# A change to a kernel

A Trainium2 kernel in raw Bass. Each change is traced through the code before it is run; then its result is given, and at the end why.

## The inputs

The reference program's inputs, by name, type and shape:

~~~text
L0_attn_hidden: float32 [4, 1024, 256]
L0_attn_Wq: float32 [256, 256]
L0_attn_Wk: float32 [256, 256]
L0_attn_Wv: float32 [256, 256]
L0_attn_Wo: float32 [256, 256]
L0_ffn_gate_w: float32 [8, 256]
L0_ffn_lb_bias: float32 [8]
L0_ffn_expert_gate_w: float32 [8, 128, 256]
L0_ffn_expert_up_w: float32 [8, 128, 256]
L0_ffn_expert_down_w: float32 [8, 256, 128]
L0_ffn_shared_gate_w: float32 [256, 256]
L0_ffn_shared_up_w: float32 [256, 256]
L0_ffn_shared_down_w: float32 [256, 256]
~~~

## The kernel

This version passes the check below. Parts that the changes do not touch are left out, as marked.

~~~python
from contextlib import ExitStack
import concourse.bass as bass
from concourse import mybir
F32 = mybir.dt.float32
F32R = mybir.dt.float32r
I32 = mybir.dt.int32
BF16 = mybir.dt.bfloat16
ALU = mybir.AluOpType
ACT = mybir.ActivationFunctionType
AX = mybir.AxisListType
P = 128
D = 256
KT = D // P
H, HD = 16, 16
WIN = 64
GT = 256
TPG = GT // P
BPG = GT // WIN
HPT = P // HD
QH = HPT // 2
E = 8
EI = 128
MASKED = -1.0e30
EPS = 1e-5
K = 2
ZR = D + 2
def expert_tiles(T):
    return -(-((K * T + E * (P - 1)) // P) // 8) * 8
def constants(T):
    at, c = {}, 0
    for name, n in (("token", T // P), ("before", P), ("region", E), ("expert", E), ("lower", E * E),
                    ("upto", E * E), ("tile_rows", T // P), ("tile", expert_tiles(T)), ("choice", K), ("quad", HPT // 2), ("index", 1)):
        at[name] = (c, n)
        c += n
    return at, c
def layer(nc, x, wqkvo, wgate, bias, wffn, identity, consts, out):
    T = x.shape[0]
    NT = T // P
    NG = T // GT
    GPB = 1024 // GT
    XC = 8
    NS = wffn.shape[1] - E
    NTS = expert_tiles(T)
    REGION = T + P
    GA = 5
    NU = 3
    NW = E + NS
    at, NCONST = constants(T)
    with ExitStack() as ctx:
        def sb(name, shape, dt=F32):
            return ctx.enter_context(nc.sbuf_tensor(name, shape, dt))
        def sem(name):
            return ctx.enter_context(nc.semaphore(name))
        def f(ap):
            return ap.bitcast(F32)
# ... lines 56 to 74 left out
        oT = sb("oT", [P, 2, 2, BPG, WIN], F32R)
        z = sb("z", [P, GPB, TPG, ZR])
        zT = sb("zT", [P, 2, KT, GT], F32R)
        graw = sb("graw", [P, KT, E])
# ... lines 79 to 93 left out
        before = sb("before", [P, P], BF16)
# ... lines 95 to 102 left out
        slots = sb("slots", [P, TPG, E])
        slot = sb("slot", [P, GPB, K, TPG], I32)
        fill = sb("fill", [P, ZR])
        fill_at = sb("fill_at", [P, E], I32)
# ... lines 107 to 114 left out
        ps = ctx.enter_context(nc.psum_tensor("ps", [P, 8, 512], F32))
        S = [ps[:, 2 * i:2 * i + 2, :] for i in range(2)]
# ... lines 117 to 125 left out
        NY = len(ya)
# ... lines 127 to 134 left out
        def const(name):
            return cst[:, at[name][0]:at[name][0] + at[name][1]]
# ... lines 137 to 142 left out
        PV, RT, BANK_A, BANK_B = 4, 5, 6, 7
# ... lines 144 to 170 left out
        s_halo = sem("key_halo_copied")
        s_S, s_R, s_RT = sem("scores_in_psum"), sem("block_maxima"), sem("maxima_transposed")
        s_nm, s_nh, s_nl = sem("neg_max"), sem("neg_max_hi"), sem("neg_max_lo")
        s_mr = [sem("mrow_loaded_0"), sem("mrow_loaded_1")]
# ... lines 175 to 184 left out
        s_rk, s_cum, s_sl, s_ix, s_sc = (sem("ranking_step"), sem("places_in_psum"), sem("places_copied"),
                                         sem("slots_ready"), [sem(f"rows_scattered_{i}") for i in range(GPB)])
        s_dg, s_tb, s_dw, s_wb = (sem("table_columns"), sem("table_in_psum"), sem("weight_column"), sem("tile_weights_in_psum"))
        s_wD = sem("shared_down_weights_loaded")
# ... lines 189 to 202 left out
        s_hf = sem("hidden_ready")
        s_yd, s_acc, s_out = sem("ffn_out_in_psum"), sem("rows_accumulated"), sem("out_stored")
        z_slots = nc.dram_tensor("z_slots", (E * REGION + P, ZR), F32, kind="Internal").ap()
        y_rows = nc.dram_tensor("y_rows", (K * T, D), F32, kind="Internal").ap()
        zT_dram = nc.dram_tensor("zT_scratch", (NG, P, 2 * KT * GT), F32, kind="Internal").ap()
        def wait_apart(eng, s, value):
            if not isinstance(value, int):
                value = eng.to_reg(value)
                eng.wait_ge(s_w, 16)
            eng.wait_ge(s, value)
        def after(eng, s, value):
            if not isinstance(value, int) or value > 0:
                eng.wait_ge(s, value)
        def weights_at(w):
            return (w + E) % NW
        def sweep(eng, step, prologue, epilogue):
            prologue()
            for g in range(NG):
                step(g, g // GPB, g % GPB, g % 2, min(g, 3), min(NG - 1 - g, 2))
            epilogue()
        def sweep_tiles(eng, tile, begin=None):
            def eight(q, first, last):
                if begin:
                    begin(q)
                for m in range(8):
                    tile(q, m, first, last)
            for q in range(NTS // 8):
                eight(q, q == 0, q == NTS // 8 - 1)
        def later(q, m, d):
            return 8 * q + m + d, q + (m + d) // 8, (m + d) % 8
        XPC = NT // XC
        with nc.Block() as block:
            @block.sync
            def _(eng):
                xv = x.rearrange("(t p) d -> p t d", p=P)
                eng.dma_start(xs[:, 0:TPG, :], xv[:, 0:TPG, :]).then_inc(s_x0, 16)
                eng.dma_start(wraw[:, 0:1024], wqkvo[:, 0:1024]).then_inc(s_w, 16)
                eng.dma_start(identf[:, :], identity).then_inc(s_id, 16)
                eng.dma_start(xs[:, TPG:XPC, :], xv[:, TPG:XPC, :]).then_inc(s_x[0], 16)
                eng.dma_start(cst[:, :], consts).then_inc(s_const, 16)
                eng.dma_start(wraw[:, 1024:2048], wqkvo[:, 1024:2048]).then_inc(s_w2, 16)
                eng.dma_start(graw[:, :, :], wgate).then_inc(s_const, 16)
                eng.dma_start(biasb[:, :], bias.partition_broadcast(P)).then_inc(s_const, 16)
                def load_x(i):
                    eng.dma_start(xs[:, i * XPC:(i + 1) * XPC, :],
                                  xv[:, i * XPC:(i + 1) * XPC, :]).then_inc(s_x[i], 16)
                load_x(1)
                eng.wait_ge(s_w2, 16)
                for i in range(2, XC):
                    load_x(i)
                def load_weights(w):
                    after(eng, s_wFl, 2 * (w - 1))
                    eng.dma_start(wraw_of[:, w % 2, :], wffn[:, weights_at(w), :]).then_inc(s_wf[w % 2], 16)
                load_weights(0)
                load_weights(1)
                eng.dma_start(wD[:, :, :], wffn[:, E:E + NS, 4 * P:6 * P]).then_inc(s_wD, 16)
                def load_mrow(b, pb):
                    for part, ready in enumerate((s_nh, s_nl)):
                        eng.wait_ge(ready, b + 1)
                        eng.dma_start(shift[32 * part:P:64, pb, :].rearrange("m (a c) -> m a c", c=32),
                                      negs[32 * part:32 * part + 32, pb, :]).then_inc(s_mr[pb], 16)
                def store_zt(G):
                    eng.wait_ge(s_zTl, G + 1)
                    eng.wait_ge(s_zTh, G + 1)
                    dst = zT_dram[G] if isinstance(G, int) else zT_dram[bass.ds(G, 1), :, :].rearrange("o p c -> p (o c)")
                    eng.dma_start(dst, f(zT[:, :, :, :]).rearrange("p a k c -> p (a k c)")).then_inc(s_zst, 16)
                def step(g, turn, place, par, old, ahead):
                    for n in range(BPG):
                        if ahead or n < BPG - 1:
                            load_mrow(BPG * g + n + 1, (n + 1) % 2)
                        if n == 1 and 4 <= g < NW + 2:
                            load_weights(g - 2)
                        if n == 1 and old >= 2:
                            store_zt(g - 2)
                def prologue():
                    eng.wait_ge(s_pad, 1)
                    load_mrow(0, 0)
                def epilogue():
                    eng.wait_ge(s_S, BPG * NG)
                    eng.wait_ge(s_zst, 32)
                    for g in range(2):
                        eng.dma_start(f(zt_of[g][0]), zT_dram[g].rearrange("p (a k c) -> p a k c", a=2, k=KT)
                                      ).then_inc(zt_of[g][1], 16)
                    store_zt(NG - 2)
                    store_zt(NG - 1)
                    eng.wait_ge(s_zst, 16 * NG)
                sweep(eng, step, prologue, epilogue)
                eng.wait_ge(s_setup, 1)
                eng.wait_ge(s_fo, 1)
                fill_regs = [eng.alloc_register(f"fill_{e}") for e in range(E)]
                eng.load(fill_regs, fill_at[0:1, :])
                for e in range(E):
                    row = eng.snap(fill_regs[e], min_val=0, max_val=E * REGION - P)
                    eng.dma_start(z_slots[bass.ds(row, P), :], fill[:, :]).then_inc(s_fill, 16)
                eng.dma_start(z_slots[E * REGION:E * REGION + P, :], fill[:, :]).then_inc(s_fill, 16)
                eng.wait_ge(s_fill, 16 * (E + 1))
                for c in range(GPB):
                    eng.wait_ge(s_sc[c], 64 * NG // GPB)
                eng.wait_ge(s_tab, 1)
                row_regs = [eng.alloc_register(f"row_{m}") for m in range(8)]
                def rows_of(q):
                    eng.load(row_regs, tile_row[0:1, bass.ds(8 * q, 8)])
                def load_rows(q8, m8, first, last):
                    t, q, m = later(q8, m8, 0)
                    row = eng.snap(row_regs[m8], min_val=0, max_val=E * REGION)
                    after(eng, s_T, t - 7)
                    after(eng, s_ds, t - 7)
                    eng.dma_start(zin[:, m, :], z_slots[bass.ds(row, P), :]).then_inc(s_zin[m], 16)
                sweep_tiles(eng, load_rows, rows_of)
                yv = y_rows.rearrange("(t p j) d -> p t (j d)", p=P, j=K)
                ov = out.rearrange("(t p) d -> p t d", p=P)
                def load_experts_rows(g):
                    eng.dma_start(ya[g % NY].rearrange("p j t d -> p t j d").rearrange("p t j d -> p t (j d)"),
                                  yv[:, TPG * g:TPG * (g + 1), :]).then_inc(s_ya[g % NY], 16)
                for m in range(8):
                    eng.wait_ge(s_ysc[m], 16 * (NTS // 8))
                for g in range(NY):
                    load_experts_rows(g)
                for g in range(NG):
                    eng.wait_ge(s_cb, g + 1)
                    if g + NY < NG:
                        load_experts_rows(g + NY)
                    eng.dma_start(ov[:, TPG * g:TPG * (g + 1), :], xs[:, TPG * g:TPG * (g + 1), :]).then_inc(s_out, 16)
                eng.wait_ge(s_out, 16 * NG)
            @block.gpsimd
            def _(eng):
                count = [0]
                def chain(ins):
                    count[0] += 1
                    ins.then_inc(s_pool, 1)
                    eng.wait_ge(s_pool, count[0])
                chain(eng.memset(mhalf[:, :], -0.5))
                chain(eng.memset(epsb[:, :], EPS))
                chain(eng.memset(minus1[:, :], -1.0))
                def rstd_of(which, value):
                    eng.wait_ge(s_st[which], TPG * value)
                    if which == 0:
                        after(eng, s_yz[0], TPG * (value - 1))
                        eng.tensor_tensor(minus_mean[:, 0, :], mv[:, 0, :, 0], minus1[:, :], ALU.mult).then_inc(s_mm, 1)
                    eng.tensor_tensor(rstd[:, which, :], mv[:, which, :, 1], epsb[:, :], ALU.add).then_inc(s_ve[which], 1)
                    eng.wait_ge(s_ve[which], value)
                    eng.tensor_tensor(rstd[:, which, :], rstd[:, which, :], mhalf[:, :], ALU.pow).then_inc(s_rs[which], 1)
                    if which == 0:
                        eng.wait_ge(s_rs[0], value)
                        eng.wait_ge(s_mm, value)
                        eng.tensor_tensor(minus_mean[:, 1, :], minus_mean[:, 0, :], rstd[:, 0, :], ALU.mult).then_inc(s_sh, 1)
                eng.memset(shift[:, :, :], 0.0).then_inc(s_pad, 1)
                eng.memset(rmax[:, :, :], 0.0).then_inc(s_pad, 1)
                chain(eng.memset(maskf[:, :], 0.0))
                for lo in (0, 64):
                    for c, q, base in ((0, 1, -1), (64, -1, 0)):
                        sl = maskf[lo:lo + 64, c:c + 64]
                        chain(eng.affine_select(out=sl, in_=sl, compare_op=ALU.is_ge, fill=MASKED, base=base,
                                                pattern=[[q, WIN]], channel_multiplier=-q))
                chain(eng.tensor_copy(window_mask[:, :], maskf[:, :]))
                chain(eng.memset(maskf[:, 0:64], MASKED))
                chain(eng.tensor_copy(mask_first[:, :], maskf[:, :]))
                rstd_of(0, 1)
                eng.wait_ge(s_id, 16)
                eng.tensor_copy(identb[:, :], identf[:, :]).then_inc(s_masks, 1)
                eng.memset(onesb[:, :], 1.0).then_inc(s_masks, 1)
                chain(eng.memset(onesf[:, :], 1.0))
                rstd_of(0, 2)
                eng.wait_ge(s_const, 48)
                chain(eng.tensor_copy(before[:, :], const("before")))
                chain(eng.memset(fill[:, 0:D], 0.0))
                chain(eng.memset(fill[:, D:D + 1], 1.0 * K * T))
                chain(eng.memset(fill[:, D + 1:D + 2], -1.0))
                eng.memset(seen[:, :], 0.0).then_inc(s_setup, 1)
                eng.wait_ge(s_setup, 1)
                def places(G, c):
                    eng.wait_ge(s_rk, 8 * (G + 1))
                    eng.tensor_tensor(picked[:, K, :, :], chosen[:, G % 2, 0, :, :],
                                      const("expert").unsqueeze(1).to_broadcast([P, TPG, E]), ALU.mult).then_inc(s_pl, 1)
                    eng.wait_ge(s_sl, G + 1)
                    eng.tensor_tensor(picked[:, 0:K, :, :], slots[:, :, :].unsqueeze(1).to_broadcast([P, K, TPG, E]),
                                      chosen[:, G % 2, :, :, :], ALU.mult).then_inc(s_pl, 1)
                    eng.tensor_tensor(seen[:, :], seen[:, :], sel[:, TPG * G, :], ALU.add).then_inc(s_pl, 1)
                    eng.wait_ge(s_pl, 8 * G + 3)
                    eng.tensor_tensor(seen[:, :], seen[:, :], sel[:, TPG * G + 1, :], ALU.add).then_inc(s_pl, 1)
                    for n, w in ((5, 4), (6, 2), (7, 1)):
                        eng.tensor_tensor(picked[:, :, :, 0:w], picked[:, :, :, 0:w], picked[:, :, :, w:2 * w],
                                          ALU.add).then_inc(s_pl, 1)
                        eng.wait_ge(s_pl, 8 * G + n)
                    eng.tensor_copy(slot[:, c, :, :], picked[:, 0:K, :, 0]).then_inc(s_ix, 1)
                    eng.tensor_copy(z[:, c, :, D + 1], picked[:, K, :, 0]).then_inc(s_pl, 1)
                def scatter(G, c, pairs=range(TPG * K)):
                    if 0 in pairs:
                        eng.wait_ge(s_pl, 8 * (G + 1))
                        eng.wait_ge(s_ix, G + 1)
                    for n in pairs:
                        t, j = n // K, n % K
                        eng.indirect_dma_start(z_slots, bass.IndirectOffsetOnAxis(ap=slot[:, c, j, t:t + 1], axis=0),
                                               z[:, c, t, :], None, bounds_check=E * REGION - 1,
                                               oob_is_err=False).then_inc(s_sc[c], 16)
                def step(g, turn, place, par, old, ahead):
                    if g and g + 2 < NG:
                        rstd_of(0, g + 3)
                    if g >= GPB:
                        places(g - GPB, place)
                        scatter(g - GPB, place, (0, 1))
                    if not ahead:
                        scatter(g - GPB, place, (2, 3))
                        places(g - 3, (place + 1) % GPB)
                    if old:
                        if g > GPB:
                            eng.wait_ge(s_sc[(g - 1) % GPB], 64 * ((g - 1) // GPB))
                        rstd_of(1, g)
                    if g >= GPB and ahead:
                        scatter(g - GPB, place, (2, 3))
                def prologue():
                    rstd_of(0, 3)
                def epilogue():
                    scatter(NG - 4, 0)
                    places(NG - 3, 1)
                    scatter(NG - 3, 1)
                    eng.wait_ge(s_sc[(NG - 1) % GPB], 64 * ((NG - 1) // GPB))
                    rstd_of(1, NG)
                    places(NG - 2, 2)
                    scatter(NG - 2, 2)
                    places(NG - 1, 3)
                    scatter(NG - 1, 3)
                sweep(eng, step, prologue, epilogue)
                def rows_out(q8, m8, first, last):
                    t, q, m = later(q8, m8, 0)
                    wait_apart(eng, s_y1, t + 1)
                    wait_apart(eng, s_ds, t + 1)
                    eng.indirect_dma_start(y_rows, bass.IndirectOffsetOnAxis(ap=dest[:, m:m + 1], axis=0),
                                           yo[:, m, :], None, bounds_check=K * T - 1, oob_is_err=False
                                           ).then_inc(s_ysc[m], 16)
                sweep_tiles(eng, rows_out)
                for g in range(NG):
                    rows = ya[g % NY]
                    eng.wait_ge(s_ya[g % NY], 16 * (g // NY + 1))
                    eng.tensor_tensor(rows[:, 0, :, :], rows[:, 0, :, :], rows[:, 1, :, :], ALU.add).then_inc(s_yy, 1)
            @block.tensor
            def _(eng):
                def product(out, lhsT, rhs, start, stop, skip=False):
                    for n, (a, b) in enumerate(((0, 0), (0, 1), (1, 0))):
                        mm = eng.matmul(out, lhsT(a), rhs(b), start=start and n == 0,
                                        stop=stop and n == 2, skip_group_check=skip)
                    return mm
                def bank(n):
                    return ps[:, n, :].rearrange("p (a c) -> p a c", a=2)
                def transposes(src, out_bank, s_done):
                    for k in range(KT):
                        for t in range(TPG):
                            mm = eng.transpose(bank(out_bank)[:, k, t * P:(t + 1) * P],
                                               src[:, t, k * P:(k + 1) * P], identf[:, :])
                    mm.then_inc(s_done, 1)
                def yT_of(G):
                    eng.wait_ge(s_yz[0], TPG * (G + 1))
                    transposes(y, BANK_A, s_yTp)
                def q_of(G, chunks=range(KT), ks=range(KT)):
                    if 0 in chunks and 0 in ks:
                        eng.wait_ge(s_yTl, G + 1)
                    for m in chunks:
                        for k in ks:
                            mm = product(bank(BANK_A)[:, m, :], lambda a: wA[:, a, 0, k, m * P:(m + 1) * P],
                                         lambda b: yT[:, b, k, :], k == 0, k == KT - 1)
                    if KT - 1 in chunks:
                        mm.then_inc(s_qp, 1)
                def k_of(G, chunks=range(KT), ks=range(KT), to=BANK_A):
                    if 0 in chunks and 0 in ks and to == BANK_A:
                        eng.wait_ge(s_qs, G + 1)
                    for m in chunks:
                        for k in ks:
                            mm = product(bank(to)[:, m, :], lambda a: wA[:, a, 1, k, m * P:(m + 1) * P],
                                         lambda b: yT[:, b, k, :],
                                         k == 0, k == KT - 1)
                    if KT - 1 in chunks:
                        mm.then_inc(s_kp, 1)
                def v_of(G, tiles=range(TPG), ks=range(KT), read=s_k):
                    if 0 in tiles and 0 in ks:
                        eng.wait_ge(read, G + 1)
                    for t in tiles:
                        for k in ks:
                            mm = product(bank(BANK_A)[:, t, :], lambda a: yT[:, a, k, t * P:(t + 1) * P],
                                         lambda b: wA[:, b, 2, k, :], k == 0, k == KT - 1)
                    if TPG - 1 in tiles:
                        mm.then_inc(s_vp, 1)
                def scores_of(b, par, n, mask):
                    rows = [slice(64 * c, 64 * c + 64) for c in range(2)]
                    for c in range(2):
                        eng.matmul(S[n % 2][:, c, :].rearrange("p (h q) -> p h q", q=WIN), mask[rows[c], :],
                                   identb[rows[c], 64 * c:64 * c + 64].unsqueeze(1).to_broadcast([64, HPT, WIN]),
                                   start=True, stop=False)
                    for m in range(KT):
                        for c in range(2):
                            mm = eng.matmul(S[n % 2][:, c, m * QH * WIN:(m + 1) * QH * WIN],
                                            kT[rows[c], par, m, n:n + 2, :].rearrange("p a c -> p (a c)"),
                                            bd[rows[c], par, m, n, :, :].rearrange("p h q -> p (h q)"),
                                            start=False, stop=m == KT - 1)
                    mm.then_inc(s_S, 1)
                def maxima_T(b, n):
                    eng.wait_ge(s_R, b + 1)
                    if n is not None:
                        eng.wait_ge(s_nm, b)
                    eng.transpose(ps[:, RT, 0:P], rmax[:, (n or 0) % 2, :], identf[:, :]).then_inc(s_RT, 1)
                def shift_of(b, g, n):
                    eng.wait_ge(s_mr[n % 2], 32 * (2 * g + n // 2 + 1))
                    for c in range(2):
                        mm = eng.matmul(S[n % 2][:, c, :], onesb[64 * c:64 * c + 64, :], shift[64 * c:64 * c + 64, n % 2, :],
                                        start=False, stop=True, skip_group_check=True)
                    mm.then_inc(s_M, 1)
                def pv_of(b, par, n, wait):
                    eng.wait_ge(s_P, b + 1)
                    if wait:
                        eng.wait_ge(s_oTl, b)
                    v = (vm, vt)[n % 2]
                    for r in range(2 * KT):
                        for i in range(4):
                            h = HPT * (r % 2) + 4 * (r // 2) + i
                            mm = eng.matmul(pv[32 * i:32 * i + 32, r, :], v[:, par, n // 2, h, :],
                                            probs[:, n % 2, h * WIN:(h + 1) * WIN], start=True, stop=True)
                    mm.then_inc(s_pv, 1)
                def pvT_of(b):
                    eng.wait_ge(s_pvc, b + 1)
                    for c in range(KT):
                        mm = eng.transpose(ps[:, PV, (KT + c) * P:(KT + c + 1) * P], pvs[:, c * P:(c + 1) * P],
                                           identf[:, :])
                    mm.then_inc(s_pvT, 1)
                def oT_of(b):
                    eng.wait_ge(s_o, b + 1)
                    eng.transpose(o_T, o[:, :], identf[:, :]).then_inc(s_oTp, 1)
                def wo_of(G, tiles=range(TPG)):
                    if 0 in tiles:
                        eng.wait_ge(s_oTl, BPG * (G + 1))
                        after(eng, s_zTl, G)
                    for t in tiles:
                        for c in range(2):
                            mm = product(bank(BANK_B)[:, t, :], lambda a: oT[:, a, c, 2 * t:2 * t + 2, :].rearrange("p b q -> p (b q)"),
                                         lambda b: wA[:, b, 3, c, :], c == 0, c == 1)
                        mm.then_inc(s_wo, 1)
                def zT_of(G, c):
                    eng.wait_ge(s_x2, TPG * (G + 1))
                    eng.wait_ge(s_yz[1], TPG * (G + 1))
                    after(eng, s_lg, G)
                    transposes(z[:, c], BANK_B, s_zTp)
                def logits_of(G, tiles=range(TPG)):
                    if 0 in tiles:
                        eng.wait_ge(s_zTl, G + 1)
                    for t in tiles:
                        for k in range(KT):
                            for a in range(2):
                                mm = eng.matmul(ps[:, BANK_B, 16 * t:16 * t + 16], zT[:, a, k, t * P:(t + 1) * P],
                                                wG[:, a, k, :, :].rearrange("p a e -> p (a e)"),
                                                start=(k == 0 and a == 0), stop=(k == KT - 1 and a == 1))
                    if TPG - 1 in tiles:
                        mm.then_inc(s_lgp, 1)
                def places_of(G):
                    eng.wait_ge(s_rk, 8 * (G + 1))
                    after(eng, s_ix, G)
                    one = [sel[:, bass.ds(TPG * G + t, 1), :].rearrange("p o e -> p (o e)") for t in range(TPG)]
                    out = [ps[:, RT, 256 + E * t:256 + E * (t + 1)] for t in range(TPG)]
                    eng.matmul(out[0], before[:, :], one[0], start=True, stop=False)
                    eng.matmul(out[0], onesb[:, :], seen[:, :], start=False, stop=True)
                    eng.matmul(out[1], before[:, :], one[1], start=True, stop=False)
                    eng.matmul(out[1], onesb[:, :], one[0], start=False, stop=False)
                    eng.matmul(out[1], onesb[:, :], seen[:, :], start=False, stop=True).then_inc(s_cum, 1)
                def step(g, turn, place, par, old, ahead):
                    for n in range(BPG):
                        b = BPG * g + n
                        n2, par2 = (n + 1) % BPG, par if n < BPG - 1 else 1 - par
                        if ahead or n < BPG - 1:
                            if n == BPG - 1:
                                eng.wait_ge(s_bd, g + 2)
                                eng.wait_ge(s_k, g + 2)
                                eng.wait_ge(s_halo, g + 1)
                            if old or n:
                                eng.wait_ge(s_P, b)
                            first = n == BPG - 1 and place == GPB - 1
                            scores_of(b + 1, par2, n2, mask_first if first else window_mask)
                        shift_of(b, g, n)
                        if n == 1:
                            eng.wait_ge(s_v, g + 1)
                        if old or n:
                            pv_of(b - 1, 1 - par if n == 0 else par, (n - 1) % BPG, old or n > 1)
                        project = (q_of, k_of, v_of)[n] if ahead and n < BPG - 1 else None
                        if project:
                            project(g + 1, (0,), (0,))
                        if n == 1 and not ahead:
                            logits_of(g - 2)
                        if old == 3 and n == (3 if ahead else 2):
                            places_of(g - 3)
                        if n == 3 and not ahead:
                            places_of(g - 2)
                        if ahead or n < BPG - 1:
                            if n == 0 and old == 3:
                                eng.wait_ge(s_sl, g - 3)
                            maxima_T(b + 1, n2)
                        if project:
                            project(g + 1, (0,), (1,))
                        if n == 3 and ahead and old >= 2:
                            eng.wait_ge(s_x2, TPG * g)
                            logits_of(g - 2, (0,))
                        if old or n:
                            pvT_of(b - 1)
                        if n == 3 and ahead and old >= 2:
                            logits_of(g - 2, (1,))
                        if n == 3 and ahead == 2:
                            eng.wait_ge(s_v, g + 2)
                            yT_of(g + 2)
                        if n == 0 and old >= 2:
                            zT_of(g - 2, (place - 2) % GPB)
                        if project:
                            project(g + 1, (1,))
                        if n == 1 and not ahead:
                            eng.wait_ge(s_lg, g - 1)
                        if n in (1, 2) and old:
# ... lines 613 to 615 left out
                        if n == 3 and not ahead:
                            zT_of(g - 1, (place - 1) % GPB)
                def prologue():
                    eng.wait_ge(s_pad, 1)
                    for i in range(12):
                        eng.matmul(ps[:, 2, :], shift[:, 0, 0:P], shift[:, 1, :], start=True, stop=True)
                    eng.wait_ge(s_id, 16)
                    yT_of(0)
                    eng.wait_ge(s_wAl, 1)
                    q_of(0)
                    eng.wait_ge(s_wAl, 2)
                    k_of(0, to=BANK_B)
                    eng.wait_ge(s_wAl, 3)
                    v_of(0, read=s_qs)
                    eng.wait_ge(s_masks, 2)
                    eng.wait_ge(s_bd, 1)
                    eng.wait_ge(s_bd2, 2)
                    eng.wait_ge(s_k, 1)
                    scores_of(0, 0, 0, mask_first)
                    eng.wait_ge(s_v, 1)
                    yT_of(1)
                    maxima_T(0, None)
                    eng.wait_ge(s_setup, 1)
# ... lines 639 to 659 left out
                def epilogue():
                    pv_of(BPG * NG - 1, 1, BPG - 1, True)
                    pvT_of(BPG * NG - 1)
                    logits_of(NG - 2)
                    oT_of(BPG * NG - 1)
                    eng.wait_ge(s_wFl, 2 * NW)
                    eng.wait_ge(s_wD, 16)
                    gate_up(0, (0,))
                    eng.wait_ge(s_lg, NG - 1)
                    wo_of(NG - 1)
                    gate_up(0, (1,))
                    gate_up(1)
                    places_of(NG - 2)
                    gate_up(2)
                    zT_of(NG - 1, GPB - 1)
                    down(0)
                    gate_up(3, (0,))
                    logits_of(NG - 1)
                    gate_up(3, (1,))
                    down(1)
                    gate_up(4)
                    eng.wait_ge(s_rk, 8 * NG)
                    eng.wait_ge(s_ix, NG - 1)
                    for n, column in enumerate((sel[:, NT - 2, :], sel[:, NT - 1, :], seen[:, :])):
                        mm = eng.matmul(ps[:, RT, 288:288 + E], onesb[:, :], column, start=n == 0, stop=n == 2)
                    mm.then_inc(s_cnt, 1)
                    places_of(NG - 1)
                    down(2)
                    gate_up(5)
                    eng.wait_ge(s_dg, 1)
                    eng.matmul(ps[:, BANK_B, 64:64 + 2 * NTS], onesf[:, :], probs[:, 0, 64:64 + 2 * NTS],
                               start=True, stop=True).then_inc(s_tb, 1)
                    down(3)
                    gate_up(6)
                    down(4)
                    gate_up(7)
                    eng.wait_ge(s_cs, 1)
                    eng.matmul(ps[:, BANK_B, 0:E], onesf[:, :], wsum, start=True, stop=True).then_inc(s_tot, 1)
                    down(5)
                    gate_up(8)
                    eng.wait_ge(s_dw, 1)
                    eng.matmul(ps[:, BANK_B, 256:256 + NTS], onesf[:, :], diag[2], start=True, stop=True).then_inc(s_wb, 1)
                    down(6)
                    gate_up(9)
                    for i in range(7, NS * GA):
                        down(i)
                sweep(eng, step, prologue, epilogue)
                expert_regs = [eng.alloc_register(f"expert_{m}") for m in range(16)]
                def experts_of(q):
                    eng.load(expert_regs[8 * (q % 2):8 * (q % 2) + 8], tile_ei[0:1, bass.ds(8 * q, 8)])
                def weights(e, a, c0, c1):
                    return wF[a][:, bass.ds(e, 1), c0:c1].rearrange("p o c -> p (o c)")
                def rows_T(t, q, m):
                    eng.wait_ge(s_zin[m], 16 * (q + 1))
                    after(eng, s_zl, t - 1)
                    for k in range(KT):
                        mm = eng.transpose(ps[:, 4 + m % 2, k * P:(k + 1) * P], zin[:, m, k * P:(k + 1) * P], identf[:, :])
                    mm.then_inc(s_T, 1)
                def tile_gate_up(t, q, m):
                    e = eng.snap(expert_regs[t % 16], min_val=0, max_val=E - 1)
                    eng.wait_ge(s_zl, t + 1)
                    after(eng, s_h1, t - 1)
                    for k in range(KT):
                        mm = product(ps[:, m % 2, 0:2 * P], lambda a: z1[:, m % 2, a, k * P:(k + 1) * P],
                                     lambda b: weights(e, b, 2 * k * P, 2 * (k + 1) * P), k == 0, k == KT - 1)
                    mm.then_inc(s_g1, 1)
                def hidden_T(t, q, m):
                    eng.wait_ge(s_h1, t + 1)
                    if isinstance(t, int) and t == 1:
                        eng.wait_ge(s_tw, 1)
                    after(eng, s_hTl, t - 1)
                    eng.transpose(ps[:, 6 + m % 2, 0:P], h1[:, m % 2, 1, :], identf[:, :]).then_inc(s_hT, 1)
# ... lines 732 to 764 left out
            def _(eng):
                def flat(ap):
                    return ap.rearrange("p a k c -> p (a k c)")
                def hi_of(dst, src_bank, s_in, s_out, G):
                    eng.wait_ge(s_in, G + 1)
                    eng.copy(dst, ps[:, src_bank, :].rearrange("p (a c) -> p a c", a=2)).then_inc(s_out, 1)
# ... lines 771 to 781 left out
                def q_copy(G):
                    eng.wait_ge(s_qp, G + 1)
                    eng.copy(qs[:, :], ps[:, BANK_A, :]).then_inc(s_qs, 1)
                    eng.wait_ge(s_qs, G + 1)
                def q_by_heads(G, par, heads, last=QH - 1):
                    for h in heads:
                        spread = eng.activation(bd[:, par, :, :, h, :],
                                                qs[:, :].rearrange("p (m n q) -> p m n q", m=KT, n=BPG),
                                                ACT.Copy, scale=const("quad")[:, h:h + 1])
                        if h == last:
                            spread.then_inc(s_bd, 1)
                def k_copy(G, par, at=BANK_A):
                    eng.wait_ge(s_kp, G + 1)
                    eng.copy(kT[:, par, :, 1:BPG + 1, :].rearrange("p k b c -> p k (b c)"),
                             ps[:, at, :].rearrange("p (a c) -> p a c", a=2)).then_inc(s_k, 1)
                def exp_of(b, n, first):
                    eng.wait_ge(s_M, b + 1)
                    if not (first and n < 2):
                        eng.wait_ge(s_pv, b - 1)
                    eng.activation(probs[:, n % 2, :], S[n % 2].rearrange("p a c -> p (a c)"), ACT.Exp,
                                   scale=HD ** -0.5).then_inc(s_P, 1)
                def pv_copy(b):
                    eng.wait_ge(s_pv, b + 1)
                    eng.copy(pvs[:, :], pv.rearrange("p r q -> p (r q)")).then_inc(s_pvc, 1)
                def oT_hi(b, n):
                    eng.wait_ge(s_oTp, b + 1)
                    eng.copy(oT[:, 0, :, n, :], o_T.rearrange("p (c q) -> p c q", c=2)).then_inc(s_oTh, 1)
                def normalise_y(G):
                    eng.wait_ge(s_sh, G + 1)
                    for t in range(TPG):
                        eng.activation(y[:, t, :], xs[:, TPG * G + t, :], ACT.Identity, bias=minus_mean[:, 1, t:t + 1],
                                       scale=rstd[:, 0, t:t + 1]).then_inc(s_yz[0], 1)
                def zT_hi(G, stored):
                    if stored:
                        eng.wait_ge(s_zst, 16 * G)
                    hi_of(zT[:, 0, :, :], BANK_B, s_zTp, s_zTh, G)
                def step(g, turn, place, par, old, ahead):
                    for n in range(BPG):
                        if old == 0 and n == 0:
# ... lines 821 to 854 left out
                def prologue():
                    def weights_hi(w):
                        eng.copy(wA[:, 0, w, :, :].rearrange("p k c -> p (k c)"),
                                 wraw[:, w * 512:(w + 1) * 512]).then_inc(s_wA, 1)
                    eng.wait_ge(s_w, 16)
                    weights_hi(0)
                    hi_of(yT[:, 0, :, :], BANK_A, s_yTp, s_yTh, 0)
                    weights_hi(1)
                    eng.wait_ge(s_w2, 16)
                    weights_hi(2)
                    q_copy(0)
                    eng.wait_ge(s_const, 48)
                    k_copy(0, 0, BANK_B)
                    q_by_heads(0, 0, (0, 1), 1)
                    weights_hi(3)
                    v_copy(0, 0)
                    hi_of(yT[:, 0, :, :], BANK_A, s_yTp, s_yTh, 1)
                def load_zt(i):
                    g = i // NS
                    for n in [n for n in range(g + 1, NG) if zt_order[n] == zt_order[g]][:1]:
                        eng.dma_start(f(zt_of[n][0]), zT_dram[n].rearrange("p (a k c) -> p a k c", a=2, k=KT)
                                      ).then_inc(zt_of[n][1], 16)
                def silu_of(i):
                    eng.wait_ge(s_gu, i + 1)
                    after(eng, s_hf, i - 2)
                    eng.activation(sg[:, i % NU, :], ps[:, unit_banks[i % NU], 0:GT], ACT.Silu).then_inc(s_sg, 1)
                    if i % NS == NS - 1:
                        load_zt(i)
                def epilogue():
                    zT_hi(NG - 2, True)
                    pv_copy(BPG * NG - 1)
                    oT_hi(BPG * NG - 1, BPG - 1)
                    for i in range(3):
                        silu_of(i)
                    zT_hi(NG - 1, True)
                    for i in range(3, 5):
                        silu_of(i)
                    eng.wait_ge(s_rk, 8 * NG)
                    eng.activation(esc, logits[:, :, :], ACT.Sigmoid).then_inc(s_esc, 1)
                    for i in range(5, NS * GA):
                        silu_of(i)
                sweep(eng, step, prologue, epilogue)
                def rows_hi(t, q, m):
                    eng.wait_ge(s_T, t + 1)
                    after(eng, s_g1, t - 1)
                    eng.copy(z1[:, m % 2, 0, :], ps[:, 4 + m % 2, 0:D]).then_inc(s_zh, 1)
# ... lines 901 to 908 left out
                def silu(t, q, m):
                    eng.wait_ge(s_g1, t + 1)
                    after(eng, s_h1, t - 1)
                    eng.activation(h1[:, m % 2, 0, :], ps[:, m % 2, 0:P], ACT.Silu).then_inc(s_s1, 1)
                def hidden_hi(t, q, m):
                    eng.wait_ge(s_hT, t + 1)
                    after(eng, s_d1, t - 1)
                    eng.copy(hT[:, m % 2, 0, :], ps[:, 6 + m % 2, 0:P]).then_inc(s_hTh, 1)
                def scaled(t, q, m):
                    eng.wait_ge(s_d1, t + 1)
                    after(eng, s_ysc[m], 16 * q)
                    w = tile_w[:, t:t + 1] if isinstance(t, int) else tile_w[:, bass.ds(t, 1)]
                    eng.activation(yo[:, m, :], ps[:, 2 + m % 2, 0:D], ACT.Copy, scale=w).then_inc(s_y1, 1)
# ... lines 922 to 936 left out
            def _(eng):
                def lo_of(dst, hi, src_bank, s_in, s_out, G):
                    eng.wait_ge(s_in, G + 1)
                    eng.tensor_tensor(dst, ps[:, src_bank, :].rearrange("p (a c) -> p a c", a=2), f(hi),
                                      ALU.subtract).then_inc(s_out, 1)
# ... lines 942 to 959 left out
                def maxima(b, n):
                    eng.wait_ge(s_S, b + 1)
                    eng.tensor_reduce(rmax[:, n % 2, 0:32], S[n % 2].rearrange("p a (c q) -> p (a c) q", q=32), AX.X,
                                      ALU.max, apply_transpose=True).then_inc(s_R, 1)
# ... lines 964 to 972 left out
                def o_of(b):
                    eng.wait_ge(s_pvT, b + 1)
                    eng.reciprocal(rden[:, :], pvT[:, :, HD]).then_inc(s_rc, 1)
                    eng.wait_ge(s_rc, b + 1)
                    eng.tensor_tensor(o[:, :].rearrange("p (h d) -> p h d", h=HPT), pvT[:, :, 0:HD],
                                      rden[:, :].unsqueeze(2).to_broadcast([P, HPT, HD]), ALU.mult).then_inc(s_o, 1)
                def oT_lo(b, n):
                    eng.wait_ge(s_oTh, b + 1)
                    eng.tensor_tensor(oT[:, 1, :, n, :], o_T.rearrange("p (c q) -> p c q", c=2), f(oT[:, 0, :, n, :]),
                                      ALU.subtract).then_inc(s_oTl, 1)
                def residual(G):
                    eng.wait_ge(s_wo, TPG * (G + 1))
                    for t in range(TPG):
                        xt = xs[:, TPG * G + t, :]
                        eng.tensor_tensor(xt, xt, ps[:, BANK_B, t * D:(t + 1) * D], ALU.add).then_inc(s_x2, 1)
                    eng.wait_ge(s_x2, TPG * (G + 1))
                def split_weights(w, half):
                    eng.wait_ge(s_wFh, w + 1)
                    c = slice(3 * P * half, 3 * P * (half + 1))
                    eng.tensor_tensor(wF[1][:, weights_at(w), c], wraw_of[:, w % 2, c], f(wF[0][:, weights_at(w), c]),
                                      ALU.subtract).then_inc(s_wFl, 1)
                def logits_add(G):
                    eng.wait_ge(s_lgp, G + 1)
                    eng.tensor_reduce(logits[:, bass.ds(TPG * G, TPG), :],
                                      ps[:, BANK_B, 0:32].rearrange("p (t a e) -> p t e a", t=2, a=2), AX.X,
                                      ALU.add).then_inc(s_lg, 1)
                def link(ins, value):
                    ins.then_inc(s_rk, 1)
                    eng.wait_ge(s_rk, value)
# ... lines 1002 to 1022 left out
                def places_copy(G):
                    eng.wait_ge(s_cum, G + 1)
                    after(eng, s_ix, G)
                    eng.tensor_tensor(slots[:, :, :], ps[:, RT, 256:256 + TPG * E].rearrange("p (t e) -> p t e", e=E),
                                      const("region").unsqueeze(1).to_broadcast([P, TPG, E]), ALU.add).then_inc(s_sl, 1)
                def step(g, turn, place, par, old, ahead):
                    for n in range(BPG):
                        b = BPG * g + n
# ... lines 1031 to 1035 left out
                        if n == 0 and old >= 2:
                            normalise(1, g - 2, (place - 2) % GPB)
                        if n == 1 and old == 3:
                            comparisons(g - 3, last=False)
# ... lines 1040 to 1069 left out
                        if n == 3 and not ahead:
                            places_copy(g - 2)
                            normalise(1, g - 1, (place - 1) % GPB)
                        if old or n:
                            oT_lo(b - 1, (n - 1) % BPG)
# ... lines 1075 to 1080 left out
                def prologue():
                    eng.memset(vm[:, :, :, :, 0:HD].rearrange("p a t h d -> p (a t h) d"), 0.0).then_inc(s_v1, 1)
                    for v in (vt, vm):
                        eng.memset(v[:, :, :, :, HD:2 * HD].rearrange("p a t h d -> p (a t h) d"), 1.0).then_inc(s_v1, 1)
                    eng.memset(kT[:, 0, :, 0, :], 0.0).then_inc(s_v1, 1)
                    eng.wait_ge(s_x0, 16)
                    statistics(0, 0)
                    normalise(0, 0)
                    def weights_lo(w):
                        eng.wait_ge(s_wA, w + 1)
                        eng.tensor_tensor(wA[:, 1, w, :, :].rearrange("p k c -> p (k c)"), wraw[:, w * 512:(w + 1) * 512],
                                          f(wA[:, 0, w, :, :]).rearrange("p k c -> p (k c)"), ALU.subtract).then_inc(s_wAl, 1)
                    weights_lo(0)
                    lo_of(yT[:, 1, :, :], yT[:, 0, :, :], BANK_A, s_yTh, s_yTl, 0)
                    weights_lo(1)
                    eng.wait_ge(s_x[0], 16)
                    statistics(0, 1)
                    weights_lo(2)
                    eng.wait_ge(s_qs, 1)
                    eng.wait_ge(s_const, 48)
                    for h in range(2, QH):
                        eng.tensor_scalar(bd[:, 0, :, :, h, :], qs[:, :].rearrange("p (m n q) -> p m n q", m=KT, n=BPG),
                                          const("quad")[:, h:h + 1], None, ALU.mult).then_inc(s_bd2, 1)
                    normalise(0, 1)
                    eng.wait_ge(s_pad, 2)
                    maxima(0, 0)
                    neg_max(0, 0)
                    weights_lo(3)
                    lo_of(yT[:, 1, :, :], yT[:, 0, :, :], BANK_A, s_yTh, s_yTl, 1)
                    eng.wait_ge(s_x[1], 16)
                    statistics(0, 2)
                    eng.memset(f(wG[:, 1, :, 1, :]), 0.0).then_inc(s_wG, 1)
                    eng.tensor_copy(wG[:, 0, :, 0, :], graw[:, :, :]).then_inc(s_wG, 1)
                    eng.tensor_copy(wG[:, 1, :, 0, :], graw[:, :, :]).then_inc(s_wG, 1)
                    eng.wait_ge(s_wG, 3)
                    eng.tensor_tensor(wG[:, 0, :, 1, :], graw[:, :, :], f(wG[:, 0, :, 0, :]), ALU.subtract).then_inc(s_wG, 1)
                def hidden_of(i):
                    eng.wait_ge(s_sg, i + 1)
                    after(eng, s_yd, i - 2)
                    u = i % NU
                    eng.tensor_tensor(hf[:, u, :], sg[:, u, :], ps[:, unit_banks[u], GT:2 * GT], ALU.mult).then_inc(s_hf, 1)
                def accumulate(g):
                    eng.wait_ge(s_yd, NS * (g + 1))
                    xg = xs[:, TPG * g:TPG * (g + 1), :].rearrange("p t d -> p (t d)")
                    eng.tensor_tensor(xg, xg, ps[:, 2 + (g + GA) % 2, :], ALU.add).then_inc(s_acc, 1)
                count = [0]
                def chain(ins):
                    count[0] += 1
                    ins.then_inc(s_rt, 1)
                    eng.wait_ge(s_rt, count[0])
# ... lines 1131 to 1151 left out
                def tile_places():
                    chain(eng.memset(tile_ei[:, :], 0))
                    eng.wait_ge(s_tb, 1)
                    chain(eng.tensor_scalar(tile_row[:, :], ps[:, BANK_B, 64 + NTS:64 + 2 * NTS], 1.0 * E * REGION, None, ALU.min))
                    chain(eng.tensor_scalar(tile_ei[:, 0:NTS], ps[:, BANK_B, 64:64 + NTS], 1.0 * (E - 1), None, ALU.min))
                    chain(eng.tensor_copy(tile_e[:, :], ps[:, BANK_B, 64:64 + NTS]))
                    eng.memset(h1[:, 0, 0, 0:1], 0.0).then_inc(s_tab, 1)
                def token_weights():
                    eng.wait_ge(s_esc, 1)
                    chain(eng.tensor_tensor(esc, esc, sel[:, :, :], ALU.mult))
                    chain(eng.tensor_reduce(token_sum, esc, AX.X, ALU.add))
                def weight_sums():
                    chain(eng.tensor_scalar(token_sum, token_sum, 1e-8, None, ALU.add))
                    chain(eng.reciprocal(token_sum, token_sum))
                    chain(eng.tensor_tensor(esc, esc, token_sum.unsqueeze(2).to_broadcast([P, NT, E]), ALU.mult))
                    eng.tensor_reduce(wsum, esc.rearrange("p t e -> p e t"), AX.X, ALU.add).then_inc(s_cs, 1)
                def mean_weights():
                    eng.wait_ge(s_tot, 1)
                    chain(eng.tensor_scalar(mean_w, tokens, 1.0, None, ALU.max))
                    chain(eng.reciprocal(mean_w, mean_w))
                    chain(eng.tensor_tensor(mean_w, mean_w, ps[:, BANK_B, 0:E], ALU.mult))
                def weight_column():
                    chain(eng.tensor_scalar(fit, const("expert"), e_col, None, ALU.is_equal))
                    chain(eng.tensor_tensor(fit, fit, mean_w, ALU.mult))
                    chain(eng.tensor_reduce(w_col, fit, AX.X, ALU.add))
                    eng.tensor_scalar(diag[2], identf[:, 0:NTS], w_col, None, ALU.mult).then_inc(s_dw, 1)
                def tile_weights():
                    eng.wait_ge(s_wb, 1)
                    eng.tensor_copy(tile_w[:, :], ps[:, BANK_B, 256:256 + NTS]).then_inc(s_tw, 1)
                def epilogue():
                    def zT_lo(G):
                        lo_of(zT[:, 1, :, :], zT[:, 0, :, :], BANK_B, s_zTh, s_zTl, G)
                    zT_lo(NG - 2)
                    o_of(BPG * NG - 1)
                    logits_add(NG - 2)
                    oT_lo(BPG * NG - 1, BPG - 1)
                    comparisons(NG - 2)
                    residual(NG - 1)
                    statistics(1, NG - 1)
                    ranks(NG - 2)
                    hidden_of(0)
                    normalise(1, NG - 1, 3)
                    hidden_of(1)
                    places_copy(NG - 2)
                    zT_lo(NG - 1)
                    hidden_of(2)
                    logits_add(NG - 1)
                    comparisons(NG - 1)
                    ranks(NG - 1)
                    accumulate(0)
                    places_copy(NG - 1)
                    count_tiles()
                    hidden_of(3)
                    tile_table()
                    hidden_of(4)
                    tile_places()
                    hidden_of(5)
                    accumulate(1)
                    token_weights()
                    weight_sums()
                    hidden_of(6)
                    accumulate(2)
                    mean_weights()
                    weight_column()
                    hidden_of(7)
                    hidden_of(8)
                    accumulate(3)
                    tile_weights()
                    hidden_of(9)
                sweep(eng, step, prologue, epilogue)
                def rows_lo(t, q, m):
                    eng.wait_ge(s_zh, t + 1)
                    eng.tensor_tensor(z1[:, m % 2, 1, :], ps[:, 4 + m % 2, 0:D], f(z1[:, m % 2, 0, :]),
                                      ALU.subtract).then_inc(s_zl, 1)
                def hidden(t, q, m):
                    eng.wait_ge(s_s1, t + 1)
                    after(eng, s_hT, t - 1)
                    eng.tensor_tensor(h1[:, m % 2, 1, :], h1[:, m % 2, 0, :], ps[:, m % 2, P:2 * P], ALU.mult).then_inc(s_h1, 1)
                def hidden_lo(t, q, m):
                    eng.wait_ge(s_hTh, t + 1)
                    eng.tensor_tensor(hT[:, m % 2, 1, :], ps[:, 6 + m % 2, 0:P], f(hT[:, m % 2, 0, :]),
                                      ALU.subtract).then_inc(s_hTl, 1)
                def destinations(t, q, m):
                    eng.wait_ge(s_zin[m], 16 * (q + 1))
                    after(eng, s_ysc[m], 16 * q)
                    eng.tensor_scalar(dest[:, m:m + 1], zin[:, m, D + 1:D + 2], tile_e[:, t:t + 1], zin[:, m, D:D + 1],
                                      ALU.not_equal, ALU.add).then_inc(s_ds, 1)
                def tile(q, m, first, last):
                    if not (last and m >= 6):
                        rows_lo(*later(q, m, 2))
                    if not (last and m == 7):
                        hidden(*later(q, m, 1))
                    hidden_lo(*later(q, m, 0))
                    destinations(*later(q, m, 0))
# ... lines 1246 to 1250 left out
                def combined(g):
                    eng.wait_ge(s_yy, g + 1)
                    eng.wait_ge(s_acc, max(g, GA - 1) + 1)
                    eng.tensor_tensor(xs[:, TPG * g:TPG * (g + 1), :], xs[:, TPG * g:TPG * (g + 1), :],
                                      ya[g % NY][:, 0, :, :], ALU.add).then_inc(s_cb, 1)
# ... lines 1256 to 1267 left out
def kernel(**inputs):
# ... lines 1269 to 1272 left out
    def transposed(w):
        return w.T.reshape(KT, P, w.shape[0]).transpose(1, 0, 2)
# ... lines 1275 to 1280 left out
    def expert(gate, up, down):
        return np.concatenate([np.stack([transposed(gate), transposed(up)], 2).reshape(P, -1), down.T], 1)
# ... lines 1283 to 1287 left out
    T = x.shape[0] * x.shape[1]
# ... lines 1289 to 1317 left out
    args = [nc.dram_tensor(k, v.shape, my.dt.from_np(v.dtype), kind="ExternalInput").ap() for k, v in arrays.items()]
    args.append(nc.dram_tensor("out", arrays["x"].shape, my.dt.float32, kind="ExternalOutput").ap())
# ... lines 1320 to 1323 left out
~~~

## The check

Each version is built for the chip and then run in the instruction-level simulator with its race detector on. The run must end, and the outputs must be finite and agree with the reference within bounds. A version can fail by a data race, a semaphore race, a deadlock, NaN or inf, wrong values, a read of memory that it has not written, or a refusal by the build. The simulator fills memory that was never written with NaN and refuses most reads of bytes that still belong to an earlier tile. The race detector takes semaphore waits and drains, with what follows from them, as order. Queue order serves between TensorE's matmuls and transposes, except in the row-tile case below; on another engine it does not order a compute instruction's write after an earlier compute instruction's read, whatever the distance. It also counts as data races, when nothing orders them, two engines on one PSUM bank and 32-partition quadrant, reads included; two matmuls from different row tiles of one tiling mode into one bank and quadrant; and two Pool instructions in which different Q7 cores both read or both write the same 16 partitions, the cores being counted from each operand's start partition. A wait on an engine's compute instruction covers its earlier compute instructions. Most reads of SBUF or PSUM bytes last written under another tensor's name are refused, padding included.

## Change 1, to the kernel above

~~~diff
--- before.py
+++ after.py
@@ -400,16 +400,16 @@
                         rstd_of(0, g + 3)
                     if g >= GPB:
                         places(g - GPB, place)
-                        scatter(g - GPB, place, (0, 1))
+                        for n in range(TPG * K):
+                            if n in (1, 2) and ahead:
+                                eng.wait_ge(s_S, BPG * g + n + 3)
+                            scatter(g - GPB, place, (n,))
                     if not ahead:
-                        scatter(g - GPB, place, (2, 3))
                         places(g - 3, (place + 1) % GPB)
                     if old:
                         if g > GPB:
                             eng.wait_ge(s_sc[(g - 1) % GPB], 64 * ((g - 1) // GPB))
                         rstd_of(1, g)
-                    if g >= GPB and ahead:
-                        scatter(g - GPB, place, (2, 3))
                 def prologue():
                     rstd_of(0, 3)
                 def epilogue():
~~~

### Trace

1. The diff has one file and three edits, all in the Pool `step`.
 - Edit a: `scatter(g - GPB, place, (0, 1))` becomes a loop over n = 0..3 with `scatter(..., (n,))`. When `ahead` is nonzero, `eng.wait_ge(s_S, BPG * g + n + 3)` precedes n = 1 and n = 2. It touches z, slot, z_slots, s_sc[c] and s_S.
 - Edit b: the `not ahead` call `scatter(g - GPB, place, (2, 3))` goes; `places(g - 3, ...)` stays.
 - Edit c: the trailing `scatter(..., (2, 3))` after `rstd_of(1, g)` goes.

2. Are all scatters still issued once? TPG*K = 4. For g = 4 the old order was pairs 0, 1, `rstd_of(1,4)`, 2, 3; the new one is 0, 1, 2, 3, `rstd_of(1,4)`. At g = NG-1 both issue 0 to 3, then `places(NG-4, 0)`. The epilogue still covers G = NG-4 to NG-1. Each G adds 64 to s_sc[G % 4], so the final `64 * NG // GPB` holds.

3. Does a single-element tuple lose a wait? `if 0 in pairs` fires for n = 0 only, waiting s_pl >= 8(G+1) and s_ix >= G+1. Pool has passed both before it issues n = 1, 2, 3, so slot and z column D+1 are finished for both t.

4. Pairs 2 and 3 used to come after the s_st[1] wait inside `rstd_of(1, g)`. Did that wait protect z[:, c, 1, :]? `places(G)` starts with `eng.wait_ge(s_rk, 8 * (G + 1))`. Those increments come from Vector's ranking of G, which uses logits of G. Those logits follow zT_of(G), and that waits `s_yz[1], TPG * (G + 1)`, counting both t. The normalised rows of both t therefore precede any scatter of G.

5. Can the new waits be met? `scores_of(b + 1)` raises s_S to b+2, with b = 4g+n. PE step g gives 4g+2, 4g+3, 4g+4 and, for nonzero `ahead`, 4g+5. Pool needs 4g+4 before n = 1 and 4g+5 before n = 2. At g = 4 these are 20 and 21; at g = NG-2 they are 4NG-4 and 4NG-3, below the total 4NG. At g = NG-1 no wait is added.

6. Does PE need later Pool work to reach 4g+5? What sits behind the wait is scatters 1 to 3, `rstd_of(1, g)`, and step g+1.
 - `zT_of(g-2)` at n = 0 needs `normalise(1, g-2)`, hence rstd_of(1, g-1), Pool step g-1.
 - q, k, v of g+1 use yT(g+1), whose rstd_of(0, g+2) ran at the head of Pool step g-1.
 - `maxima_T` at n = 0 waits s_sl >= g-3. places_copy(g-4) needs s_ix >= g-4, from places(g-5) in Pool step g-1.
 - places_of(g-3), logits_of and yT_of(g+2) at n = 3 stand after the scores; rstd_of(0, g+3) and places(g-4) are ahead of the new waits anyway.

7. Could another queue close the cycle? Sync's store_zt(g-2) needs s_zTl >= g-1, which hangs on the same zT_of(g-2). Vector's printed `normalise(1, g-1, ...)` inside step g is only under `not ahead`, where Pool has no new wait. Pool step g-1 ends after s_S >= 4g+1, from PE step g-1, before anything step g asks. Parts of the Vector and Scalar `step` are left out; the printed lines put no use of rstd_of(1, g) before the scores at n = 3.

8. Does z get overwritten while a scatter reads it? `rstd_of(1, g)` releases normalise(1, g-1) into z[(g-1)%4]. Before it, Pool waits s_sc[(g-1)%4] >= 64*((g-1)//4). At g = 5 that is s_sc[0] >= 64, all four of G = 0 from step 4. At g = 8 it is s_sc[3] >= 64, issued in step 7. All 64 are required, matching the Trainium skill's DMA page: only the full count means landed.

9. Could s_sc[c] be met by mixed increments? G = 4 adds to s_sc[0] in step 8, after the step 5 wait for 64. So 64 can come only from G = 0. s_S is raised by PE's scores alone, in order.

10. Same-engine hazards on Pool: in the last step `places(NG-4)` rewrites picked after scatter n = 0 waited s_pl for the previous group, so those reads are done. rstd_of(1, g) shares no buffer with the scatters. No operand shape changes: `slot[:, c, j, t:t + 1]` and `z[:, c, t, :]` are as before.

11. Forecast: the riskiest addition is the s_S wait of 4g+5, a possible cycle through the second rstd. It is closed because step g consumes rstd_of(1, g-1), and rstd_of(1, g) is first needed in step g+1. No fault stands; a pass is expected.

Verdict before the run: it passes the check (chance of passing: 91 in 100).

### Result

The version passed the check. It also gave the right result on a Trainium2 chip.

## Why change 1 passed

A near version deadlocked:

~~~text
DeadlockException: Deadlock detected!
simulate(): machine quiescent with 19 timeline(s) still parked — deadlock:
  core 0 I-10487: parked on SemWait { wait: SyncWait { sync_type: semaphore, id: 135, ant_name: Some("y_shift_ready"), wait_mode: sem_ge_imm, wait_value: Some(8), wait_reg: None }, receive_overhead_ns: 8 }
  core 0 I-12541: parked on SemWait { wait: SyncWait { sync_type: semaphore, id: 137, ant_name: Some("rstd_1_ready"), wait_mode: sem_ge_imm, wait_value: Some(4), wait_reg: None }, receive_overhead_ns: 7 }
[cut]
~~~

From that version to this one:

~~~diff
--- before.py
+++ after.py
@@ -403,5 +403,5 @@
                         for n in range(TPG * K):
                             if n in (1, 2) and ahead:
-                                eng.wait_ge(s_S, BPG * (g + 1) + n + 2)
+                                eng.wait_ge(s_S, BPG * g + n + 3)
                             scatter(g - GPB, place, (n,))
                     if not ahead:
~~~

The easiest break was the new `eng.wait_ge(s_S, BPG * g + n + 3)`: Pool parks there with `rstd_of(1, g)` still behind it. It asks for 4g+4 and 4g+5. With `ahead` nonzero, tensor step g brings s_S to 4g+5 through `scores_of(b + 1, par2, n2, ...)`, and the printed waits before those scores need nothing after Pool's wait. At g = 4 the values are 20 and 21.

The near version asked `BPG * (g + 1) + n + 2`, that is 4g+7 and 4g+8: 23 and 24 at g = 4. Tensor step 5 reaches 22 at n = 0, then meets `zT_of(g - 2, (place - 2) % GPB)` for group 3, which waits `s_yz[1], TPG * (G + 1)` = 8. That needs `rstd_of(1, 4)`, queued behind Pool's wait for 23: a cycle.

The message agrees. A wait on `rstd_1_ready` for 4 is likely Vector's `normalise` of group 3, and a wait on `y_shift_ready` for 8 is likely `normalise_y(7)`, fed by `rstd_of(0, 8)` in Pool step 5, never reached. The message names no engines. The deciding rule, a wait in one queue holding everything behind it, comes from the code and this message.

The trace in hindsight. The forecast was right. Steps 5 and 6, with step 11's "first needed in step g+1", decided it: 4g+5 lies within tensor step g. That clause of step 11 is false at g = NG-1, where the `not ahead` call `zT_of(g - 1, (place - 1) % GPB)` needs `rstd_of(1, g)` in the same step; no s_S wait is added there, so the conclusion stands.

Step 7's "Pool step g-1 ends after s_S >= 4g+1" does not rest on an s_S wait of Pool's own at g = 4, because Pool step 3 lies outside `if g >= GPB` and has no s_S wait. The conclusion stands, since the change adds no wait to step 3.

The other counts recompute: 20 and 21, 64 per group, and s_sc[3] >= 64 at g = 8.

Step 7 leaned on left-out Vector and Scalar `step` lines, and step 4 on left-out ranking lines. The pass settles the doubt that a hidden line there needs `rstd_of(1, g)` early; the chip run gave the right result too.

To carry over. When a wait for another engine's progress is put ahead of work that this engine feeds back, find the last count the other engine reaches before it needs that work, and check that the waited value is no larger.
